# A change to a kernel

A Trainium2 kernel in Tile for eight cores. Each change is traced through the code before it is run; then its result is given, and at the end why.

## The inputs

From the reference program:

~~~python
kernel_name = 'mk_xattn_ffn_d1_seqx_r8_8c8be4'
~~~

The reference program's inputs, by name, type and shape, before any split over the cores:

~~~text
x: bfloat16 [4, 256, 256]
ctx_2048: bfloat16 [4, 256, 256]
mask_Bx1xS2_ff0: bfloat16 [4, 1, 256]
L0_ffn_gate_w: bfloat16 [16, 256]
L0_ffn_w1: bfloat16 [16, 176, 256]
L0_ffn_w2: bfloat16 [16, 256, 176]
L0_ffn_w3: bfloat16 [16, 176, 256]
L0_ffn_sw1: bfloat16 [352, 256]
L0_ffn_sw2: bfloat16 [256, 352]
L0_ffn_sw3: bfloat16 [352, 256]
~~~

## The kernel

This version passes the check below.

~~~python
import concourse.bass as bass
from concourse import mybir
from concourse.libnrt import PhysicalAddress, get_dma_mask_from_physical, logical_to_physical_core_id
from concourse.masks import make_identity
F32 = mybir.dt.float32
BF16 = mybir.dt.bfloat16
I16 = mybir.dt.int16
ALU = mybir.AluOpType
ACTF = mybir.ActivationFunctionType
AX = mybir.AxisListType
ENG = mybir.EngineType
ALL8 = ("core_a", "core_b", "hbm")
INTER = 176
UNIT = 352
NU = 9
SH = 8
def input_shard_spec():
    return {
        "x": (("core_a", "core_b"), "hbm", None),
        "ctx_2048": (("core_a", "core_b"), None, None),
        "mask_Bx1xS2_ff0": (("core_a", "core_b"), None, None),
        "L0_ffn_w1": (ALL8, None, None),
        "L0_ffn_w2": (ALL8, None, None),
        "L0_ffn_w3": (ALL8, None, None),
    }
def kernel(tc, ins, outs):
    nc = tc.nc
    x, ctx, mask = ins["x"], ins["ctx_2048"], ins["mask_Bx1xS2_ff0"]
    out = outs[0]
    groups = [list(range(8))]
    V, S, G, T = nc.vector, nc.scalar, nc.gpsimd, nc.tensor
    with tc.sbuf_pool(name="cst", bufs=1) as cp, tc.sbuf_pool(name="wk", bufs=3) as wk, \
            tc.psum_pool(name="ps", bufs=5) as pp, tc.psum_pool(name="ph", bufs=2) as ph, \
            tc.psum_pool(name="py", bufs=1) as py, \
            tc.manual_schedule(engines={ENG.PE, ENG.Activation, ENG.DVE, ENG.Pool, ENG.SP}):
        def ct(shape, dt, name):
            return cp.tile(shape, dt, name=name)
        def ps(shape, dt, name):
            return pp.tile(shape, dt, name=name, tag="ps")
        def pt(shape, dt, name):
            return ph.tile(shape, dt, name=name, tag="ph")
        x_sb = ct([128, 256], BF16, "x_sb")
        c_sb = ct([128, 2, 256], BF16, "c_sb")
        mk = ct([128, 256], BF16, "mk")
        gw = ct([16, 256], BF16, "gw")
        nat = {}
        def load_up(nm, w):
            t = ct([88, 4, 256], BF16, nm + "n")
            nc.sync.dma_start(out=t[:], in_=w.rearrange("(c p) d -> p c d", p=88))
            nat[nm] = t
        nc.scalar.dma_start(out=x_sb[:], in_=x.rearrange("b s d -> (b s) d"))
        nc.sync.dma_start(out=c_sb[:], in_=ctx.rearrange("b (h p) n -> p (b h) n", p=128))
        S.preload_act_table(ACTF.Silu)
        load_up("w1", ins["L0_ffn_w1"].rearrange("e i d -> (e i) d"))
        load_up("w3", ins["L0_ffn_w3"].rearrange("e i d -> (e i) d"))
        t = ct([128, 2, 2, INTER], BF16, "w2n")
        for e in range(2):
            nc.sync.dma_start(out=t[:, :, e, :], in_=ins["L0_ffn_w2"][e, :, :].rearrange("(h p) i -> p h i", p=128))
        nat["w2"] = t
        nc.sync.dma_start(out=gw[:], in_=ins["L0_ffn_gate_w"][:, :])
        nc.sync.dma_start(out=mk[:], in_=mask[0, 0:1, :].broadcast_to([128, 256]))
        load_up("sw1", ins["L0_ffn_sw1"])
        load_up("sw3", ins["L0_ffn_sw3"])
        t = ct([128, 2, UNIT], BF16, "sw2n")
        nc.sync.dma_start(out=t[:], in_=ins["L0_ffn_sw2"].rearrange("(h p) i -> p h i", p=128))
        nat["sw2"] = t
        idf = ct([128, 128], F32, "idf")
        idb = ct([128, 128], BF16, "idb")
        one = ct([1, 128], F32, "one")
        mhalf = ct([128, 1], F32, "mhalf")
        am = ct([1, 2], F32, "am")
        ama = ct([1, 8, 2], F32, "ama")
        W1 = ct([128, NU, 2, UNIT], BF16, "W1")
        W3 = ct([128, NU, 2, UNIT], BF16, "W3")
        W2 = ct([128, NU, 3, 256], BF16, "W2")
        my1 = ct([128, 2, UNIT], BF16, "my1")
        my3 = ct([128, 2, UNIT], BF16, "my3")
        my2 = ct([128, 3, 256], BF16, "my2")
        fin = ct([128, 256], BF16, "fin")
        every = ct([128, 8, 256], BF16, "every")
        h_all = ct([128, NU, 384], BF16, "h_all")
        s_all = ct([128, NU, UNIT], BF16, "s_all")
        V.memset(every[:], 0.0)
        with tc.collective(replica_groups=groups, shared_outs=[ama[:], W1[:, 0:8], W3[:, 0:8], W2[:, 0:8], every[:]], sems=5) as cc:
            s_am, s_w1, s_w3, s_w2, s_out = cc.sems
            make_identity(nc, idf[:])
            make_identity(nc, idb[:])
            V.memset(one[:], 1.0 / 448.0)
            V.memset(mhalf[:], -0.5)
            V.memset(my2[96:128, 2, :], 0.0)
            V.memset(W2[96:128, SH, 2, :], 0.0)
            G.memset(h_all[:, :, UNIT:384], 0.0)
            def up_t(nm):
                p = ps([128, 2, UNIT], BF16, "wt")
                for k in range(2):
                    for c in range(4):
                        T.transpose(p[:, k, c * 88:(c + 1) * 88], nat[nm][:, c, k * 128:(k + 1) * 128], idb[0:88, 0:88])
                return p
            def down_t(src):
                p = ps([128, 3, 256], BF16, "wt")
                for c, n in ((0, 128), (1, 128), (2, 96)):
                    for hh in range(2):
                        T.transpose(p[0:n, c, hh * 128:(hh + 1) * 128], src[:, hh, c * 128:c * 128 + n], idb[:])
                return p
            def down_e(dst, p, e1):
                e1(dst[:, 0:2, :], p[:, 0:2, :])
                e1(dst[0:96, 2, :], p[0:96, 2, :])
            def share(dst, src, sem):
                cc.remote_dma_broadcast_einops(dst[:, 0:8].rearrange("p r k i -> p r (k i)"), src[:].rearrange("p k i -> p (k i)"),
                                               remote_sem=sem, repeat="R p f -> S p R f")
            st = ct([128, 6], F32, "st")
            mv = ct([128, 2], F32, "mv")
            ve = ct([128, 1], F32, "ve")
            rstd = ct([128, 1], F32, "rstd")
            xc = ct([128, 256], F32, "xc")
            xn = ct([128, 256], F32, "xn")
            rm = ct([128, 1], F32, "rm")
            pm = ct([128, 2], F32, "pm")
            amc = ct([1, 1], F32, "amc")
            V.bn_stats(st[:], x_sb[:])
            V.bn_aggr(mv[:], st[:])
            V.tensor_scalar(ve[:], mv[:, 1:2], 1e-5, None, ALU.add)
            G.tensor_tensor(rstd[:], ve[:], mhalf[:], ALU.pow)
            V.tensor_scalar(xc[:], x_sb[:], mv[:, 0:1], None, ALU.subtract)
            V.tensor_reduce(pm[:, 1:2], c_sb[:], AX.XY, ALU.max, apply_absolute_value=True)
            V.tensor_reduce(rm[:], xc[:], AX.X, ALU.max, apply_absolute_value=True)
            V.tensor_scalar(pm[:, 0:1], rm[:], rstd[:], 1e-12, ALU.mult, ALU.max)
            p1 = up_t("w1")
            pc = ps([1, 128], F32, "pc")
            T.transpose(pc[:], pm[:, 1:2], idf[:])
            px = pt([1, 128], F32, "px")
            T.transpose(px[:], pm[:, 0:1], idf[:])
            V.tensor_reduce(amc[:], pc[:], AX.X, ALU.max)
            V.tensor_reduce(am[:, 0:1], px[:], AX.X, ALU.max)
            V.tensor_scalar(am[:, 1:2], amc[:], 1e-12, None, ALU.max)
            S.mul(xn[:], xc[:], rstd[:])
            S.copy(my1[:], p1[:])
            cc.remote_dma_broadcast_einops(ama[:], am[:], remote_sem=s_am, repeat="R p f -> S p R f")
            share(W1, my1, s_w1)
            xnT = py.tile([128, 256], F32, name="xnT", tag="py")
            for k in range(2):
                T.transpose(xnT[:, k * 128:(k + 1) * 128], xn[:, k * 128:(k + 1) * 128], idf[:])
            xnS = ct([128, 256], F32, "xnS")
            S.copy(xnS[:], xnT[:])
            p3 = up_t("w3")
            V.tensor_copy(my3[:], p3[:])
            share(W3, my3, s_w3)
            gwf = ct([16, 256], F32, "gwf")
            xm = ct([128, 256], F32, "xm")
            G.tensor_copy(gwf[:], gw[:])
            G.tensor_tensor(xm[:], x_sb[:], mk[:], ALU.add)
            cc.wait_inc(s_am, 16, acquire=[ama[:]])
            amp = pt([128, 8, 2], F32, "amp")
            T.matmul(amp[:].rearrange("p r c -> p (r c)"), one[:], ama[:].rearrange("p r c -> p (r c)"), start=True, stop=True)
            amx = ct([128, 2], F32, "amx")
            sc = ct([128, 2], F32, "sc")
            inv = ct([128, 1], F32, "inv")
            V.tensor_reduce(amx[:], amp[:].rearrange("p r c -> p c r"), AX.X, ALU.max)
            V.reciprocal(sc[:], amx[:])
            qx = ct([128, 256], BF16, "qx")
            qc = ct([128, 512], BF16, "qc")
            vx, vmx, mx, yx = (ct([128, 256], BF16, n) for n in ("vx", "vmx", "mx", "yx"))
            vc, vmc, mc, yc = (ct([128, 512], BF16, n) for n in ("vc", "vmc", "mc", "yc"))
            xsx = ct([128, 256], F32, "xsx")
            xsc = ct([128, 512], F32, "xsc")
            cf = c_sb[:].rearrange("p h n -> p (h n)")
            h0, h1 = slice(0, 256), slice(256, 512)
            def floor_(vm, v):
                V.tensor_scalar(vm, v, 2.0 ** -6, 16.0, ALU.max, ALU.mult)
            def magic(m, vm):
                V.tensor_scalar(m.bitcast(I16), vm.bitcast(I16), 0x7F80, 0x0040, ALU.bitwise_and, ALU.bitwise_or)
            def add(y, xs, m):
                V.scalar_tensor_tensor(y, xs, -448.0, m, ALU.max, ALU.add)
            S.activation(vx[:], xnS[:], ACTF.Abs, scale=sc[:, 0:1])
            S.activation(vc[:, h1], cf[:, h1], ACTF.Abs, scale=sc[:, 1:2])
            S.activation(vc[:, h0], cf[:, h0], ACTF.Abs, scale=sc[:, 1:2])
            G.tensor_scalar(xsc[:, h1], cf[:, h1], sc[:, 1:2], 448.0, ALU.mult, ALU.min)
            G.tensor_scalar(xsc[:, h0], cf[:, h0], sc[:, 1:2], 448.0, ALU.mult, ALU.min)
            V.tensor_scalar(xsx[:], xnS[:], sc[:, 0:1], 448.0, ALU.mult, ALU.min)
            V.tensor_tensor(inv[:], amx[:, 0:1], amx[:, 1:2], ALU.mult)
            floor_(vmx[:], vx[:])
            magic(mx[:], vmx[:])
            floor_(vmc[:, h1], vc[:, h1])
            add(yx[:], xsx[:], mx[:])
            magic(mc[:, h1], vmc[:, h1])
            floor_(vmc[:, h0], vc[:, h0])
            add(yc[:, h1], xsc[:, h1], mc[:, h1])
            magic(mc[:, h0], vmc[:, h0])
            V.tensor_tensor(qx[:], yx[:], mx[:], ALU.subtract)
            G.tensor_tensor(qc[:, h1], yc[:, h1], mc[:, h1], ALU.subtract)
            add(yc[:, h0], xsc[:, h0], mc[:, h0])
            V.tensor_tensor(qc[:, h0], yc[:, h0], mc[:, h0], ALU.subtract)
            p2 = down_t(nat["w2"][:].rearrange("p h e i -> p h (e i)"))
            down_e(my2, p2, S.copy)
            share(W2, my2, s_w2)
            gwp = pt([128, 2, 16], F32, "gwp")
            for k in range(2):
                T.transpose(gwp[:, k, :], gwf[:, k * 128:(k + 1) * 128], idf[0:16, 0:16])
            gwT = ct([128, 2, 16], F32, "gwT")
            S.mul(gwT[:], gwp[:], 0.5)
            q1 = up_t("sw1")
            S.copy(W1[:, SH], q1[:])
            q3 = up_t("sw3")
            S.copy(W3[:, SH], q3[:])
            q2 = down_t(nat["sw2"])
            warm = pt([128, 512], F32, "warm")
            def busy(n, cols=512):
                for _ in range(n):
                    T.matmul(warm[:, 0:cols], idb[:], cf[:, 0:cols], start=True, stop=True)
            busy(2)
            at = ps([128, 256], F32, "at")
            for k in range(2):
                T.matmul(at[:], qx[:, k * 128:(k + 1) * 128], qc[:, k * 256:(k + 1) * 256], start=k == 0, stop=k == 1)
            x1 = ct([128, 256], F32, "x1")
            rsum = ct([128, 1], F32, "rsum")
            V.scalar_tensor_tensor(x1[:], at[:], inv[:], xm[:], ALU.mult, ALU.add, accum_out=rsum[:])
            busy(2)
            st2 = ct([128, 6], F32, "st2")
            mv2 = ct([128, 2], F32, "mv2")
            ve2 = ct([128, 1], F32, "ve2")
            rs2 = ct([128, 1], F32, "rs2")
            tf = ct([128, 256], F32, "tf")
            V.tensor_scalar(tf[:], x1[:], 256.0, rsum[:], ALU.mult, ALU.subtract)
            V.bn_stats(st2[:], x1[:])
            tpf = pt([128, 2, 128], F32, "tpf")
            for k in range(2):
                T.transpose(tpf[:, k, :], tf[:, k * 128:(k + 1) * 128], idf[:])
            busy(1)
            tT = ct([128, 2, 128], BF16, "tT")
            tTf = ct([128, 2, 128], F32, "tTf")
            S.copy(tT[:], tpf[:])
            V.bn_aggr(mv2[:], st2[:])
            V.tensor_copy(tTf[:], tpf[:])
            V.tensor_scalar(ve2[:], mv2[:, 1:2], 1e-5, 65536.0, ALU.add, ALU.mult)
            G.tensor_tensor(rs2[:], ve2[:], mhalf[:], ALU.pow)
            cc.wait_inc(s_w1, 16, acquire=[W1[:, 0:8]])
            cc.wait_inc(s_w3, 16, acquire=[W3[:, 0:8]])
            cc.wait_inc(s_w2, 16, acquire=[W2[:, 0:8]])
            order = [SH] + list(range(8))
            yp = py.tile([128, 256], F32, name="yp", tag="py")
            hT = {}
            def mm_a(u):
                a = ps([128, UNIT], F32, "a")
                for k in range(2):
                    T.matmul(a[:], tT[:, k, :], W1[:, u, k, :], start=k == 0, stop=k == 1)
                S.activation(s_all[:, u, :], a[:], ACTF.Silu, scale=rs2[:])
            def mm_b(u):
                b = ps([128, UNIT], F32, "b")
                for k in range(2):
                    T.matmul(b[:], tT[:, k, :], W3[:, u, k, :], start=k == 0, stop=k == 1)
                if u == SH:
                    V.scalar_tensor_tensor(h_all[:, u, 0:UNIT], b[:], rs2[:], s_all[:, u, :], ALU.mult, ALU.mult)
                else:
                    for e in range(2):
                        c = slice(e * INTER, (e + 1) * INTER)
                        V.scalar_tensor_tensor(h_all[:, u, c], b[:, c], g[:, 2 * u + e:2 * u + e + 1], s_all[:, u, c], ALU.mult, ALU.mult)
            def tr(u):
                hp = pt([128, 3, 128], BF16, "hp")
                for c in range(3):
                    T.transpose(hp[:, c, :], h_all[:, u, c * 128:(c + 1) * 128], idb[:])
                hT[u] = ct([128, 3, 128], BF16, f"hT{u}")
                S.copy(hT[u][:], hp[:])
            def mm_y(u):
                n = order.index(u)
                for c in range(3):
                    T.matmul(yp[:], hT[u][:, c, :], W2[:, u, c, :], start=n == 0 and c == 0, stop=n == NU - 1 and c == 2)
            m8 = ct([128, 8], F32, "m8")
            d = ct([128, 16], F32, "d")
            th = ct([128, 16], F32, "th")
            den = ct([128, 16], F32, "den")
            ex = ct([128, 16], F32, "ex")
            sm = ct([128, 1], F32, "sm")
            gm = ct([128, 16], F32, "gm")
            g = ct([128, 16], F32, "g")
            mm_a(SH)
            lgp = pt([128, 16], F32, "lgp")
            for k in range(2):
                T.matmul(lgp[:], tTf[:, k, :], gwT[:, k, :], start=k == 0, stop=k == 1)
            V.max(m8[:], lgp[:])
            V.tensor_scalar(d[:], lgp[:], m8[:, 0:1], None, ALU.subtract)
            mm_a(0)
            S.activation(th[:], d[:], ACTF.Tanh, scale=rs2[:])
            mm_a(1)
            V.tensor_scalar(den[:], th[:], -1.0, 1.0, ALU.mult, ALU.add)
            V.reciprocal(den[:], den[:])
            V.scalar_tensor_tensor(ex[:], th[:], 1.0, den[:], ALU.add, ALU.mult, accum_out=sm[:])
            mm_b(SH)
            V.scalar_tensor_tensor(gm[:], lgp[:], m8[:, 1:2], ex[:], ALU.is_ge, ALU.mult)
            V.reciprocal(sm[:], sm[:])
            V.tensor_scalar(g[:], gm[:], sm[:], rs2[:], ALU.mult, ALU.mult)
            mm_a(2)
            mm_b(0)
            down_e(W2[:, SH], q2, S.copy)
            for i in range(1, 8):
                tr(order[i - 1])
                if i + 2 < 8:
                    mm_a(i + 2)
                mm_b(i)
                if i >= 4:
                    mm_y(order[i - 4])
            tr(6)
            mm_y(order[4])
            tr(7)
            for i in range(5, 9):
                mm_y(order[i])
            V.tensor_tensor(fin[:], yp[:], x1[:], ALU.add)
            for arm in tc.SwitchCoreId([ENG.Pool]):
                node, rank = arm.node_id_4, arm.logical % 8
                first = arm.logical - rank
                def phys(r):
                    return logical_to_physical_core_id(first + r, node, trn_type="TRN2")
                to = PhysicalAddress.from_phys(phys(0), node_id=node)
                cc.remote_dma(every[:, rank, :], fin[:], remote_sem=s_out, pid=to.pnc, routing_id=to.rid,
                              dma_engine_mask=get_dma_mask_from_physical(phys(rank), phys(0)))
                if rank == 0:
                    total = sum(get_dma_mask_from_physical(phys(r), phys(0)).bit_count() for r in range(8))
                    cc.wait_inc(s_out, total, acquire=[every[:]])
        nc.sync.dma_start(out=out.rearrange("b s d -> (b s) d").rearrange("(r p) f -> p r f", p=128), in_=every[:])
~~~

## The check

Each version is built for the chip and then run in the instruction-level simulator with its race detector on. The run must end, and the outputs must be finite and agree with the reference within bounds. A version can fail by a data race, a semaphore race, a deadlock, NaN or inf, wrong values, a read of memory that it has not written, or a refusal by the build. The simulator fills memory that was never written with NaN and refuses most reads of bytes that still belong to an earlier tile. Tile gives a tile its slot at its first write; tiles of one tag take their slots in the order in which the code first writes them, while other ready work may be reordered; a deadlock over slots is found when the kernel is built. The race detector takes semaphore waits and drains, with what follows from them, as order. Queue order serves between TensorE's matmuls and transposes, except in the row-tile case below; on another engine it does not order a compute instruction's write after an earlier compute instruction's read, whatever the distance. It also counts as data races, when nothing orders them, two engines on one PSUM bank and 32-partition quadrant, reads included; two matmuls from different row tiles of one tiling mode into one bank and quadrant; and two Pool instructions in which different Q7 cores both read or both write the same 16 partitions, the cores being counted from each operand's start partition. A wait on an engine's compute instruction covers its earlier compute instructions. Most reads of SBUF or PSUM bytes last written under another tensor's name are refused, padding included.

## Change 1, to the kernel above

~~~diff
--- before.py
+++ after.py
@@ -12,8 +12,10 @@
 ALL8 = ("core_a", "core_b", "hbm")
 INTER = 176
 UNIT = 352
+PAD = 384 - UNIT
 NU = 9
 SH = 8
+REST = UNIT - 8 * PAD
 def input_shard_spec():
     return {
         "x": (("core_a", "core_b"), "hbm", None),
@@ -29,7 +31,7 @@
     out = outs[0]
     groups = [list(range(8))]
     V, S, G, T = nc.vector, nc.scalar, nc.gpsimd, nc.tensor
-    with tc.sbuf_pool(name="cst", bufs=1) as cp, tc.sbuf_pool(name="wk", bufs=3) as wk, \
+    with tc.sbuf_pool(name="cst", bufs=1) as cp, \
             tc.psum_pool(name="ps", bufs=5) as pp, tc.psum_pool(name="ph", bufs=2) as ph, \
             tc.psum_pool(name="py", bufs=1) as py, \
             tc.manual_schedule(engines={ENG.PE, ENG.Activation, ENG.DVE, ENG.Pool, ENG.SP}):
@@ -43,33 +45,34 @@
         c_sb = ct([128, 2, 256], BF16, "c_sb")
         mk = ct([128, 256], BF16, "mk")
         gw = ct([16, 256], BF16, "gw")
+        w2n = ct([128, 2, 384], BF16, "w2n")
+        sw2n = ct([128, 2, REST], BF16, "sw2n")
         nat = {}
         def load_up(nm, w):
             t = ct([88, 4, 256], BF16, nm + "n")
             nc.sync.dma_start(out=t[:], in_=w.rearrange("(c p) d -> p c d", p=88))
             nat[nm] = t
-        nc.scalar.dma_start(out=x_sb[:], in_=x.rearrange("b s d -> (b s) d"))
+        nc.sync.dma_start(out=x_sb[:], in_=x.rearrange("b s d -> (b s) d"))
         nc.sync.dma_start(out=c_sb[:], in_=ctx.rearrange("b (h p) n -> p (b h) n", p=128))
         S.preload_act_table(ACTF.Silu)
         load_up("w1", ins["L0_ffn_w1"].rearrange("e i d -> (e i) d"))
         load_up("w3", ins["L0_ffn_w3"].rearrange("e i d -> (e i) d"))
-        t = ct([128, 2, 2, INTER], BF16, "w2n")
-        for e in range(2):
-            nc.sync.dma_start(out=t[:, :, e, :], in_=ins["L0_ffn_w2"][e, :, :].rearrange("(h p) i -> p h i", p=128))
-        nat["w2"] = t
         nc.sync.dma_start(out=gw[:], in_=ins["L0_ffn_gate_w"][:, :])
         nc.sync.dma_start(out=mk[:], in_=mask[0, 0:1, :].broadcast_to([128, 256]))
+        for e in range(2):
+            nc.sync.dma_start(out=w2n[:, :, e * INTER:(e + 1) * INTER], in_=ins["L0_ffn_w2"][e, :, :].rearrange("(h p) i -> p h i", p=128))
         load_up("sw1", ins["L0_ffn_sw1"])
         load_up("sw3", ins["L0_ffn_sw3"])
-        t = ct([128, 2, UNIT], BF16, "sw2n")
-        nc.sync.dma_start(out=t[:], in_=ins["L0_ffn_sw2"].rearrange("(h p) i -> p h i", p=128))
-        nat["sw2"] = t
+        sw2 = ins["L0_ffn_sw2"].rearrange("(h p) i -> p h i", p=128)
+        nc.sync.dma_start(out=sw2n[:], in_=sw2[:, :, 8 * PAD:UNIT])
+        pid = nc.sync.partition_id()
+        nc.sync.dma_start(out=w2n[:, :, UNIT:384], in_=sw2[:, :, bass.ds(pid * PAD, PAD)])
         idf = ct([128, 128], F32, "idf")
         idb = ct([128, 128], BF16, "idb")
         one = ct([1, 128], F32, "one")
         mhalf = ct([128, 1], F32, "mhalf")
-        am = ct([1, 2], F32, "am")
-        ama = ct([1, 8, 2], F32, "ama")
+        am = {c: ct([1, 1], F32, "am" + c) for c in "xc"}
+        ama = {c: ct([1, 9, 1], F32, "ama" + c) for c in "xc"}
         W1 = ct([128, NU, 2, UNIT], BF16, "W1")
         W3 = ct([128, NU, 2, UNIT], BF16, "W3")
         W2 = ct([128, NU, 3, 256], BF16, "W2")
@@ -80,34 +83,28 @@
         every = ct([128, 8, 256], BF16, "every")
         h_all = ct([128, NU, 384], BF16, "h_all")
         s_all = ct([128, NU, UNIT], BF16, "s_all")
+        make_identity(nc, idf[:])
+        make_identity(nc, idb[:])
+        V.memset(mhalf[:], -0.5)
+        V.memset(one[:], 1.0 / 448.0)
+        for c in "xc":
+            V.memset(ama[c][:, 8, :], 1e-12)
         V.memset(every[:], 0.0)
-        with tc.collective(replica_groups=groups, shared_outs=[ama[:], W1[:, 0:8], W3[:, 0:8], W2[:, 0:8], every[:]], sems=5) as cc:
-            s_am, s_w1, s_w3, s_w2, s_out = cc.sems
-            make_identity(nc, idf[:])
-            make_identity(nc, idb[:])
-            V.memset(one[:], 1.0 / 448.0)
-            V.memset(mhalf[:], -0.5)
-            V.memset(my2[96:128, 2, :], 0.0)
-            V.memset(W2[96:128, SH, 2, :], 0.0)
-            G.memset(h_all[:, :, UNIT:384], 0.0)
+        with tc.collective(replica_groups=groups, sems=6,
+                           shared_outs=[ama["x"][:, 0:8], ama["c"][:, 0:8], W1[:, 0:8], W3[:, 0:8], W2[:, 0:8], every[:]]) as cc:
+            s_ax, s_ac, s_w1, s_w3, s_w2, s_out = cc.sems
+            s_am = {"x": s_ax, "c": s_ac}
             def up_t(nm):
                 p = ps([128, 2, UNIT], BF16, "wt")
                 for k in range(2):
                     for c in range(4):
                         T.transpose(p[:, k, c * 88:(c + 1) * 88], nat[nm][:, c, k * 128:(k + 1) * 128], idb[0:88, 0:88])
                 return p
-            def down_t(src):
-                p = ps([128, 3, 256], BF16, "wt")
-                for c, n in ((0, 128), (1, 128), (2, 96)):
-                    for hh in range(2):
-                        T.transpose(p[0:n, c, hh * 128:(hh + 1) * 128], src[:, hh, c * 128:c * 128 + n], idb[:])
-                return p
-            def down_e(dst, p, e1):
-                e1(dst[:, 0:2, :], p[:, 0:2, :])
-                e1(dst[0:96, 2, :], p[0:96, 2, :])
             def share(dst, src, sem):
                 cc.remote_dma_broadcast_einops(dst[:, 0:8].rearrange("p r k i -> p r (k i)"), src[:].rearrange("p k i -> p (k i)"),
                                                remote_sem=sem, repeat="R p f -> S p R f")
+            def send_max(c):
+                cc.remote_dma_broadcast_einops(ama[c][:, 0:8], am[c][:], remote_sem=s_am[c], repeat="R p f -> S p R f")
             st = ct([128, 6], F32, "st")
             mv = ct([128, 2], F32, "mv")
             ve = ct([128, 1], F32, "ve")
@@ -115,48 +112,50 @@
             xc = ct([128, 256], F32, "xc")
             xn = ct([128, 256], F32, "xn")
             rm = ct([128, 1], F32, "rm")
-            pm = ct([128, 2], F32, "pm")
-            amc = ct([1, 1], F32, "amc")
+            cm = ct([128, 1], F32, "cm")
+            dg = ct([128, 128], F32, "dg")
             V.bn_stats(st[:], x_sb[:])
             V.bn_aggr(mv[:], st[:])
             V.tensor_scalar(ve[:], mv[:, 1:2], 1e-5, None, ALU.add)
             G.tensor_tensor(rstd[:], ve[:], mhalf[:], ALU.pow)
+            V.tensor_reduce(cm[:], c_sb[:], AX.XY, ALU.max, apply_absolute_value=True)
             V.tensor_scalar(xc[:], x_sb[:], mv[:, 0:1], None, ALU.subtract)
-            V.tensor_reduce(pm[:, 1:2], c_sb[:], AX.XY, ALU.max, apply_absolute_value=True)
+            pc = ps([1, 128], F32, "pc")
+            T.transpose(pc[:], cm[:], idf[:])
+            V.tensor_reduce(am["c"][:], pc[:], AX.X, ALU.max)
+            send_max("c")
             V.tensor_reduce(rm[:], xc[:], AX.X, ALU.max, apply_absolute_value=True)
-            V.tensor_scalar(pm[:, 0:1], rm[:], rstd[:], 1e-12, ALU.mult, ALU.max)
+            S.mul(dg[:], idf[:], rstd[:])
+            S.mul(xn[:], xc[:], rstd[:])
             p1 = up_t("w1")
-            pc = ps([1, 128], F32, "pc")
-            T.transpose(pc[:], pm[:, 1:2], idf[:])
             px = pt([1, 128], F32, "px")
-            T.transpose(px[:], pm[:, 0:1], idf[:])
-            V.tensor_reduce(amc[:], pc[:], AX.X, ALU.max)
-            V.tensor_reduce(am[:, 0:1], px[:], AX.X, ALU.max)
-            V.tensor_scalar(am[:, 1:2], amc[:], 1e-12, None, ALU.max)
-            S.mul(xn[:], xc[:], rstd[:])
+            T.matmul(px[:], rm[:], dg[:], start=True, stop=True)
+            V.tensor_reduce(am["x"][:], px[:], AX.X, ALU.max)
+            send_max("x")
             S.copy(my1[:], p1[:])
-            cc.remote_dma_broadcast_einops(ama[:], am[:], remote_sem=s_am, repeat="R p f -> S p R f")
             share(W1, my1, s_w1)
-            xnT = py.tile([128, 256], F32, name="xnT", tag="py")
-            for k in range(2):
-                T.transpose(xnT[:, k * 128:(k + 1) * 128], xn[:, k * 128:(k + 1) * 128], idf[:])
-            xnS = ct([128, 256], F32, "xnS")
-            S.copy(xnS[:], xnT[:])
-            p3 = up_t("w3")
-            V.tensor_copy(my3[:], p3[:])
-            share(W3, my3, s_w3)
             gwf = ct([16, 256], F32, "gwf")
             xm = ct([128, 256], F32, "xm")
             G.tensor_copy(gwf[:], gw[:])
             G.tensor_tensor(xm[:], x_sb[:], mk[:], ALU.add)
-            cc.wait_inc(s_am, 16, acquire=[ama[:]])
-            amp = pt([128, 8, 2], F32, "amp")
-            T.matmul(amp[:].rearrange("p r c -> p (r c)"), one[:], ama[:].rearrange("p r c -> p (r c)"), start=True, stop=True)
-            amx = ct([128, 2], F32, "amx")
-            sc = ct([128, 2], F32, "sc")
+            amp, amx, sc = {}, {}, {}
             inv = ct([128, 1], F32, "inv")
-            V.tensor_reduce(amx[:], amp[:].rearrange("p r c -> p c r"), AX.X, ALU.max)
-            V.reciprocal(sc[:], amx[:])
+            def spread(c):
+                cc.wait_inc(s_am[c], 16, acquire=[ama[c][:, 0:8]])
+                amp[c] = pt([128, 9], F32, "amp" + c)
+                T.matmul(amp[c][:], one[:], ama[c][:, :, 0], start=True, stop=True)
+                amx[c], sc[c] = ct([128, 1], F32, "amx" + c), ct([128, 1], F32, "sc" + c)
+            def amax(c):
+                V.tensor_reduce(amx[c][:], amp[c][:], AX.X, ALU.max)
+            def scale(c):
+                V.reciprocal(sc[c][:], amx[c][:])
+            spread("c")
+            xnT = py.tile([128, 256], F32, name="xnT", tag="py")
+            for k in range(2):
+                T.transpose(xnT[:, k * 128:(k + 1) * 128], xn[:, k * 128:(k + 1) * 128], idf[:])
+            xnS = ct([128, 256], F32, "xnS")
+            p3 = up_t("w3")
+            spread("x")
             qx = ct([128, 256], BF16, "qx")
             qc = ct([128, 512], BF16, "qc")
             vx, vmx, mx, yx = (ct([128, 256], BF16, n) for n in ("vx", "vmx", "mx", "yx"))
@@ -171,43 +170,50 @@
                 V.tensor_scalar(m.bitcast(I16), vm.bitcast(I16), 0x7F80, 0x0040, ALU.bitwise_and, ALU.bitwise_or)
             def add(y, xs, m):
                 V.scalar_tensor_tensor(y, xs, -448.0, m, ALU.max, ALU.add)
-            S.activation(vx[:], xnS[:], ACTF.Abs, scale=sc[:, 0:1])
-            S.activation(vc[:, h1], cf[:, h1], ACTF.Abs, scale=sc[:, 1:2])
-            S.activation(vc[:, h0], cf[:, h0], ACTF.Abs, scale=sc[:, 1:2])
-            G.tensor_scalar(xsc[:, h1], cf[:, h1], sc[:, 1:2], 448.0, ALU.mult, ALU.min)
-            G.tensor_scalar(xsc[:, h0], cf[:, h0], sc[:, 1:2], 448.0, ALU.mult, ALU.min)
-            V.tensor_scalar(xsx[:], xnS[:], sc[:, 0:1], 448.0, ALU.mult, ALU.min)
-            V.tensor_tensor(inv[:], amx[:, 0:1], amx[:, 1:2], ALU.mult)
-            floor_(vmx[:], vx[:])
-            magic(mx[:], vmx[:])
+            amax("c")
+            scale("c")
+            S.activation(vc[:, h1], cf[:, h1], ACTF.Abs, scale=sc["c"][:])
+            S.copy(xnS[:], xnT[:])
+            S.activation(vc[:, h0], cf[:, h0], ACTF.Abs, scale=sc["c"][:])
+            S.activation(vx[:], xnS[:], ACTF.Abs, scale=sc["x"][:])
+            V.tensor_scalar(xsc[:], cf, sc["c"][:], 448.0, ALU.mult, ALU.min)
             floor_(vmc[:, h1], vc[:, h1])
-            add(yx[:], xsx[:], mx[:])
+            amax("x")
             magic(mc[:, h1], vmc[:, h1])
+            scale("x")
             floor_(vmc[:, h0], vc[:, h0])
             add(yc[:, h1], xsc[:, h1], mc[:, h1])
+            G.tensor_tensor(qc[:, h1], yc[:, h1], mc[:, h1], ALU.subtract)
+            V.tensor_scalar(xsx[:], xnS[:], sc["x"][:], 448.0, ALU.mult, ALU.min)
             magic(mc[:, h0], vmc[:, h0])
+            floor_(vmx[:], vx[:])
+            add(yc[:, h0], xsc[:, h0], mc[:, h0])
+            G.tensor_tensor(qc[:, h0], yc[:, h0], mc[:, h0], ALU.subtract)
+            magic(mx[:], vmx[:])
+            V.tensor_tensor(inv[:], amx["x"][:], amx["c"][:], ALU.mult)
+            add(yx[:], xsx[:], mx[:])
             V.tensor_tensor(qx[:], yx[:], mx[:], ALU.subtract)
-            G.tensor_tensor(qc[:, h1], yc[:, h1], mc[:, h1], ALU.subtract)
-            add(yc[:, h0], xsc[:, h0], mc[:, h0])
-            V.tensor_tensor(qc[:, h0], yc[:, h0], mc[:, h0], ALU.subtract)
-            p2 = down_t(nat["w2"][:].rearrange("p h e i -> p h (e i)"))
-            down_e(my2, p2, S.copy)
-            share(W2, my2, s_w2)
+            S.copy(my3[:], p3[:])
+            share(W3, my3, s_w3)
+            q1 = up_t("sw1")
+            S.copy(W1[:, SH], q1[:])
+            q3 = up_t("sw3")
+            V.tensor_copy(W3[:, SH], q3[:])
             gwp = pt([128, 2, 16], F32, "gwp")
             for k in range(2):
                 T.transpose(gwp[:, k, :], gwf[:, k * 128:(k + 1) * 128], idf[0:16, 0:16])
             gwT = ct([128, 2, 16], F32, "gwT")
             S.mul(gwT[:], gwp[:], 0.5)
-            q1 = up_t("sw1")
-            S.copy(W1[:, SH], q1[:])
-            q3 = up_t("sw3")
-            S.copy(W3[:, SH], q3[:])
-            q2 = down_t(nat["sw2"])
+            p2 = ps([128, 3, 256], BF16, "wt")
+            for c in range(3):
+                for hh in range(2):
+                    T.transpose(p2[:, c, hh * 128:(hh + 1) * 128], w2n[:, hh, c * 128:(c + 1) * 128], idb[:])
+            S.copy(my2[:], p2[:])
+            share(W2, my2, s_w2)
             warm = pt([128, 512], F32, "warm")
             def busy(n, cols=512):
                 for _ in range(n):
                     T.matmul(warm[:, 0:cols], idb[:], cf[:, 0:cols], start=True, stop=True)
-            busy(2)
             at = ps([128, 256], F32, "at")
             for k in range(2):
                 T.matmul(at[:], qx[:, k * 128:(k + 1) * 128], qc[:, k * 256:(k + 1) * 256], start=k == 0, stop=k == 1)
@@ -220,25 +226,27 @@
             ve2 = ct([128, 1], F32, "ve2")
             rs2 = ct([128, 1], F32, "rs2")
             tf = ct([128, 256], F32, "tf")
+            tT = ct([128, 2, 128], BF16, "tT")
+            tTf = ct([128, 2, 128], F32, "tTf")
             V.tensor_scalar(tf[:], x1[:], 256.0, rsum[:], ALU.mult, ALU.subtract)
             V.bn_stats(st2[:], x1[:])
-            tpf = pt([128, 2, 128], F32, "tpf")
+            tpf = ps([128, 2, 128], F32, "tpf")
             for k in range(2):
                 T.transpose(tpf[:, k, :], tf[:, k * 128:(k + 1) * 128], idf[:])
             busy(1)
-            tT = ct([128, 2, 128], BF16, "tT")
-            tTf = ct([128, 2, 128], F32, "tTf")
             S.copy(tT[:], tpf[:])
             V.bn_aggr(mv2[:], st2[:])
-            V.tensor_copy(tTf[:], tpf[:])
             V.tensor_scalar(ve2[:], mv2[:, 1:2], 1e-5, 65536.0, ALU.add, ALU.mult)
             G.tensor_tensor(rs2[:], ve2[:], mhalf[:], ALU.pow)
+            V.tensor_copy(tTf[:], tpf[:])
             cc.wait_inc(s_w1, 16, acquire=[W1[:, 0:8]])
             cc.wait_inc(s_w3, 16, acquire=[W3[:, 0:8]])
             cc.wait_inc(s_w2, 16, acquire=[W2[:, 0:8]])
-            order = [SH] + list(range(8))
             yp = py.tile([128, 256], F32, name="yp", tag="py")
             hT = {}
+            done = []
+            def chunks(u):
+                return ((0, REST),) if u == SH else tuple((c, 128) for c in range(3))
             def mm_a(u):
                 a = ps([128, UNIT], F32, "a")
                 for k in range(2):
@@ -248,22 +256,30 @@
                 b = ps([128, UNIT], F32, "b")
                 for k in range(2):
                     T.matmul(b[:], tT[:, k, :], W3[:, u, k, :], start=k == 0, stop=k == 1)
-                if u == SH:
-                    V.scalar_tensor_tensor(h_all[:, u, 0:UNIT], b[:], rs2[:], s_all[:, u, :], ALU.mult, ALU.mult)
-                else:
-                    for e in range(2):
-                        c = slice(e * INTER, (e + 1) * INTER)
-                        V.scalar_tensor_tensor(h_all[:, u, c], b[:, c], g[:, 2 * u + e:2 * u + e + 1], s_all[:, u, c], ALU.mult, ALU.mult)
+                return b
+            def gate(u, b):
+                for e in range(2):
+                    c = slice(e * INTER, (e + 1) * INTER)
+                    V.scalar_tensor_tensor(h_all[:, u, c], b[:, c], g[:, 2 * u + e:2 * u + e + 1], s_all[:, u, c], ALU.mult, ALU.mult)
+            def gate_shared(b):
+                n = 8 * PAD
+                V.scalar_tensor_tensor(h_all[:, 0:8, UNIT:384], b[:, 0:n].rearrange("p (r c) -> p r c", r=8), rs2[:],
+                                       s_all[:, SH, 0:n].rearrange("p (r c) -> p r c", r=8), ALU.mult, ALU.mult)
+                V.scalar_tensor_tensor(h_all[:, SH, 0:REST], b[:, n:UNIT], rs2[:], s_all[:, SH, n:UNIT], ALU.mult, ALU.mult)
             def tr(u):
                 hp = pt([128, 3, 128], BF16, "hp")
-                for c in range(3):
-                    T.transpose(hp[:, c, :], h_all[:, u, c * 128:(c + 1) * 128], idb[:])
                 hT[u] = ct([128, 3, 128], BF16, f"hT{u}")
-                S.copy(hT[u][:], hp[:])
+                for c, n in chunks(u):
+                    T.transpose(hp[0:n, c, :], h_all[:, u, c * 128:c * 128 + n], idb[:])
+                if u == SH:
+                    S.copy(hT[u][0:REST, 0, :], hp[0:REST, 0, :])
+                else:
+                    S.copy(hT[u][:], hp[:])
             def mm_y(u):
-                n = order.index(u)
-                for c in range(3):
-                    T.matmul(yp[:], hT[u][:, c, :], W2[:, u, c, :], start=n == 0 and c == 0, stop=n == NU - 1 and c == 2)
+                done.append(u)
+                for c, n in chunks(u):
+                    T.matmul(yp[:], hT[u][0:n, c, :], W2[0:n, u, c, :], start=len(done) == 1 and c == 0,
+                             stop=len(done) == NU and c == chunks(u)[-1][0])
             m8 = ct([128, 8], F32, "m8")
             d = ct([128, 16], F32, "d")
             th = ct([128, 16], F32, "th")
@@ -278,31 +294,38 @@
                 T.matmul(lgp[:], tTf[:, k, :], gwT[:, k, :], start=k == 0, stop=k == 1)
             V.max(m8[:], lgp[:])
             V.tensor_scalar(d[:], lgp[:], m8[:, 0:1], None, ALU.subtract)
+            S.activation(th[:], d[:], ACTF.Tanh, scale=rs2[:])
+            bs = mm_b(SH)
             mm_a(0)
-            S.activation(th[:], d[:], ACTF.Tanh, scale=rs2[:])
-            mm_a(1)
+            gate_shared(bs)
             V.tensor_scalar(den[:], th[:], -1.0, 1.0, ALU.mult, ALU.add)
             V.reciprocal(den[:], den[:])
             V.scalar_tensor_tensor(ex[:], th[:], 1.0, den[:], ALU.add, ALU.mult, accum_out=sm[:])
-            mm_b(SH)
             V.scalar_tensor_tensor(gm[:], lgp[:], m8[:, 1:2], ex[:], ALU.is_ge, ALU.mult)
             V.reciprocal(sm[:], sm[:])
             V.tensor_scalar(g[:], gm[:], sm[:], rs2[:], ALU.mult, ALU.mult)
-            mm_a(2)
-            mm_b(0)
-            down_e(W2[:, SH], q2, S.copy)
-            for i in range(1, 8):
-                tr(order[i - 1])
-                if i + 2 < 8:
-                    mm_a(i + 2)
-                mm_b(i)
-                if i >= 4:
-                    mm_y(order[i - 4])
-            tr(6)
-            mm_y(order[4])
+            q2 = ps([128, 256], BF16, "q2")
+            for hh in range(2):
+                T.transpose(q2[0:REST, hh * 128:(hh + 1) * 128], sw2n[:, hh, :], idb[:])
+            for u in range(1, 5):
+                mm_a(u)
+                if u == 1:
+                    S.copy(W2[0:REST, SH, 0, :], q2[0:REST, :])
+            tr(SH)
+            for u in range(8):
+                if u + 5 < 8:
+                    mm_a(u + 5)
+                gate(u, mm_b(u))
+                if u >= 1:
+                    tr(u - 1)
+                if u == 5:
+                    mm_y(SH)
+                if u >= 6:
+                    mm_y(2 * (u - 6))
+                    mm_y(2 * (u - 6) + 1)
             tr(7)
-            for i in range(5, 9):
-                mm_y(order[i])
+            for u in range(4, 8):
+                mm_y(u)
             V.tensor_tensor(fin[:], yp[:], x1[:], ALU.add)
             for arm in tc.SwitchCoreId([ENG.Pool]):
                 node, rank = arm.node_id_4, arm.logical % 8
~~~

### Trace

**Step 1. Hunks, in order.**
- Constants: `PAD`=32, `REST`=352−256=96. The `wk` pool goes.
- Loads: `x_sb` moves to SP; `w2n` becomes [128,2,384] and `sw2n` [128,2,96]; a DMA with offset `pid * PAD` fills `w2n[:, :, 352:384]`.
- `am` and `ama` split in two; `ama[c]` is [1,9,1] with slot 8 set to 1e-12. Setup moves before the collective. The memsets of `my2`, `W2` and `h_all` padding go.
- Six semaphores; `down_t` and `down_e` go; `send_max` comes.
- Maxima: `cm`, `dg`, and a matmul for `px`. `spread`, `amax`, `scale` work per operand.
- The quantisation is reordered; `my3`, `q1`, `q3`, `gwp`, `p2` follow it. The first `busy(2)` goes.
- `tpf` moves from tag `ph` to `ps`.
- Tail: `chunks`, `gate_shared`, a new unit order, `done` instead of `order.index`.

**Step 2. Is the redistribution of the shared expert arithmetically complete?** `gate_shared` writes `h_all[:, 0:8, UNIT:384]` from b columns 0:256 as r=8, c=32: unit r gets shared columns 32r..32r+31. Columns 256:352 go to `h_all[:, SH, 0:REST]`, 96 wide. On the down side, core r's `w2n` columns 352:384 hold `sw2[..., 32r:32r+32]`, and `sw2n` holds 256:352. Unit 0 pairs columns 0:32, unit 3 pairs 96:128, unit 7 pairs 224:256. Every shared column is counted once, provided core r sends into slot r. `repeat="R p f -> S p R f"` puts rank R in slot R, and the group is `list(range(8))`, so `pid` 0..7 matches. The largest end is 7·32+32=256, inside 352. How `partition_id()` is built is not printed; nothing printed contradicts its being the core's index.

**Step 3. Do the removed memsets leave unwritten bytes?** The old padding lay in `my2[96:128, 2]`, `W2[96:128, SH, 2]` and `h_all[..., 352:384]`.
- `w2n` columns are written 0:176, 176:352 and 352:384, so all 384 are present. `p2` is transposed for three full 128-column chunks, and `S.copy(my2[:], p2[:])` fills all of `my2`.
- `chunks(SH)` is `((0, 96),)`, so only `W2[0:96, SH, 0]` and `hT[SH][0:96, 0]` are read; the copies from `q2[0:REST]` and `hp[0:REST, 0]` write exactly those.
- `tr(0)` reads all 384 columns of `h_all[:, 0]`: 0:352 from `gate(0, ...)`, 352:384 from `gate_shared`, both earlier. The same holds through unit 7; `h_all[:, SH, 96:]` is never read.

**Step 4. Maxima exchange.** `px` = rm.T @ dg, with `dg` = diag(rstd): entry j is rm_j·rstd_j plus finite zeros. Shapes [128,1] by [128,128] give [1,128], as declared. The 1e-12 floor moved into slot 8, set by `V.memset(ama[c][:, 8, :], 1e-12)`; `ama[c][:, :, 0]` is [1,9] and the max covers all nine. Does that memset race the remote writes? The shared region is `[:, 0:8]`, disjoint from slot 8, and the memset precedes the collective.

Each stream has its own semaphore `s_ax` or `s_ac`, so one cannot satisfy the other's wait of 16. The payload falls from two floats to one. Does 16 still arrive? The same 16 served both a [1,2] payload and a [128,704] one before, so the count is evidently not set by payload shape; the printed lines do not show the split of a single element. Every core sends c and x before its first `spread`, so there is no cross-core cycle.

**Step 5. Tag `ps`, five slots.** First writes in order: pc1, p1 2, p3 3, q1 4, q3 5, p2 6, at 7, tpf 8, a(SH) 9, b(SH) 10, a0 11, q2 12, a1..a4 13–16, a5 17, b0 18, a6 19, b1 20, a7 21, b2 22, then b3..b7.
It is enough for tile n that all tiles up to n−5 are free. For p2 that means up to pc (read by the am reduction). For tpf, up to p3 (`S.copy(my3...)`, earlier). For a3 (15), up to b(SH) (10): `gate_shared(bs)` is earlier. For a4, up to a0 and its Silu. For a5 (17), up to q2 (12): its copy is issued at u==1, after a1's Silu, before a5. For b0, up to a1; for b7 (27), up to b2 (22). Every release lies earlier in program order, so no cycle forms even with fixed engine order.

**Step 6. Tags `ph` and `py`.** px, ampc, ampx, gwp, warm, lgp, hp(SH), hp(0)...
ampx needs px (reduced before `send_max("x")`); gwp needs ampc (amax c); warm needs ampx (amax x); lgp needs gwp (`S.mul(gwT...)`); hp(SH) needs warm, whose last use is `busy(1)`; hp(0) needs lgp, last read in `gm`, which precedes. In `py`, yp needs xnT, read once by `S.copy(xnS...)`. All earlier. The banks still total 5+2+1=8.

**Step 7. Could V and S wait on each other in the reordered quantisation?** S: vc h1, xnS, vc h0, vx. V: scale c, xsc, floor h1, amax x, magic h1, scale x, floor h0, ... Floor h1 needs only the first S item. vx needs scale x, which needs ampx from the PE, which needs remote data; it does not need vx. Floor vmx comes after scale x. G takes qc h1 then h0, each after its `add`. `at` reads qx and both qc halves, all written. No loop.

**Step 8. Unit loop and accumulation.** u=0: a5, b0; u=1: a6, b1, tr(0); u=4: b4, tr(3); u=5: tr(4), y(SH); u=6: tr(5), y0, y1; u=7: tr(6), y2, y3; then tr(7), y4..y7. Nine units, each after its `tr`. `start` is true only on y(SH), covering 128×256 of yp; `stop` comes at unit 7, c=2. K=96 starts at partition 0 and sits beside K=128 accumulation into the same bank. Is it another row tile? 96 rows exceed two 32-row strips starting at 0, so it occupies the full-height position. The Trainium skill says matmuls start and complete in program order.

**Step 9. Operand legality.** `gate_shared` has one PSUM input, b, beside s_all in SBUF; the Trainium skill allows the Vector engine one tensor input from PSUM. G touches only SBUF. Every bf16 transpose has an even run. `tpf` is 1 KiB, `p2` 1536 B, both within one bank. Names such as `amx`, `amxx`, `amax`, `ampx` are all distinct. W3[:, SH] is written by V and disjoint from the remote slots 0:8.

**Step 10. Weighing.** No suspicion stays open on the printed lines. The riskiest new access is `w2n[:, :, UNIT:384]` from `bass.ds(pid * PAD, PAD)`; it pairs with `gate_shared` through rank slot R, and its bound 256 lies inside 352. The one-float broadcast with a wait of 16 is next. The forecast is that the version passes.

Verdict before the run: it passes the check (chance of passing: 82 in 100).

### Result

The version read memory that it had not written, or went out of bounds.

~~~text
concourse.bass_interp.WorkerFailure: Worker process crashed during simulation: 1 (exit code 1), 3 (exit code 1), 4 (exit code 1), 5 (exit code 1), 6 (exit code 1), 7 (exit code 1), 8 (exit code 1)
Worker 1 raised RuntimeError: Attempt to read data for sbuf tensor scx_231 (id: 50) accessed memory that's uninitialized
(The other workers' errors are in this exception's `raised`, and on stderr.)
~~~

## Trying a fix

Worker 1's message names `scx_231` (id 50), an SBUF tensor read while uninitialized. `spread` makes it as `sc["x"]` with name "sc" + "x". The only write is the `V.reciprocal` in `scale("x")`, but the new line `S.activation(vx[:], xnS[:], ACTF.Abs, scale=sc["x"][:])` stands before both `amax("x")` and `scale("x")`. Tile takes dependencies in code order, so this read gets no wait on a later write; the later write would instead follow the read. Step 7 assumed the opposite wait. The repair must trace the read after `scale("x")` and before `floor_(vmx[:], vx[:])`. Moving the activation directly behind `scale("x")` does so and keeps each engine's own order. The `c` scale and the `xsx` line already follow their writers.

~~~diff
--- before.py
+++ after.py
@@ -176,5 +176,4 @@
             S.copy(xnS[:], xnT[:])
             S.activation(vc[:, h0], cf[:, h0], ACTF.Abs, scale=sc["c"][:])
-            S.activation(vx[:], xnS[:], ACTF.Abs, scale=sc["x"][:])
             V.tensor_scalar(xsc[:], cf, sc["c"][:], 448.0, ALU.mult, ALU.min)
             floor_(vmc[:, h1], vc[:, h1])
@@ -182,4 +181,5 @@
             magic(mc[:, h1], vmc[:, h1])
             scale("x")
+            S.activation(vx[:], xnS[:], ACTF.Abs, scale=sc["x"][:])
             floor_(vmc[:, h0], vc[:, h0])
             add(yc[:, h1], xsc[:, h1], mc[:, h1])
~~~

The activation now follows the reciprocal and gets its wait. ScalarE still runs `vc` h1, `xnS`, `vc` h0, then `vx`; VectorE's order is unchanged and `scale("x")` needs nothing from `vx`, so no cycle forms. No tile or slot is added. The remaining risk is a fault hidden behind the early crash, in the `partition_id` load, the one-float broadcast or the shared-column tail, none of which shows a slip on recounting. Chance of passing: 87 in 100.

The patched version passed the check.

The run confirms that putting the read behind its writer removes the refusal, and that no second fault was hidden behind it in this check; the patched version was not run on a chip. The patch cures the fault with the one dependency the data needs. It gives up no part of the change, and every engine keeps its own order of instructions.

## Why change 1 failed

Tile tracks dependencies in the order in which the code traces the accesses, so a read waits only for writes traced above it. Before the change one `V.reciprocal(sc[:], amx[:])` stood above every use of both columns. A chip would meet the fault too: ScalarE does not wait for the scale, and the reciprocal waits for ScalarE's read, so `vx` would be computed from stale bytes (not run).

The trace in hindsight. Step 7 went wrong. It said "vx needs scale x, which needs ampx from the PE" and treated that need as an order the code supplies. It asked only whether the engines could wait on each other in a loop, and never compared the written positions of `S.activation(vx[:], ...)` and `scale("x")`. Its "it does not need vx" is false as well: as the failing code is written, the reciprocal is a later write that must wait for that read. For the c half the order is right: `scale("c")` precedes `S.activation(vc[:, h1], ...)`.

Step 9 looked at names only for being distinct, not for who writes each before its first read.

Step 8 called K=96 full height by inference, but its count holds: 96 rows are three strips, which is more than two. The patched version keeps those matmuls and passes.

To carry over. When a change reorders calls, for instance after splitting a value into per-operand helpers, find for each read the write whose value it needs and check that it is traced above the read, since Tile makes a read wait only for a write traced earlier.
